# A change to a kernel

A Trainium2 kernel in raw Bass. Each change is traced through the code before it is run; then its result is given, and at the end why.

## The inputs

From the reference program:

~~~python
kernel_name = 'mk_conv_attn_hybrid_d4_conv_nchw512_r2_e3ce12'
~~~

The reference program's inputs, by name, type and shape:

~~~text
x: float32 [4, 256, 32, 32]
L0_conv_g_w: float32 [1, 256]
L0_conv_g_b: float32 [1]
L0_conv_theta_w: float32 [1, 256]
L0_conv_theta_b: float32 [1]
L0_conv_phi_w: float32 [1, 256]
L0_conv_phi_b: float32 [1]
L0_conv_w_w: float32 [256, 1]
L0_conv_w_b: float32 [256]
L0_conv_bn_gamma: float32 [256]
L0_conv_bn_beta: float32 [256]
L0_conv_bn_mean: float32 [256]
L0_conv_bn_var: float32 [256]
L0_conv_fc1_w: float32 [32, 256]
L0_conv_fc2_w: float32 [256, 32]
L1_conv_Wq: float32 [256, 256]
L1_conv_Wkv: float32 [512, 256]
L1_conv_Wo: float32 [256, 256]
L1_conv_bo: float32 [256]
L2_attn_ip_w: float32 [256, 256]
L2_attn_ip_b: float32 [256]
L2_attn_fw_ln_g: float32 [2, 256]
L2_attn_fw_ln_b: float32 [2, 256]
L2_attn_fw_slow_w: float32 [2, 776, 256]
L2_attn_fw_out_w: float32 [2, 256, 256]
L2_attn_ff_ln_g: float32 [256]
L2_attn_ff_ln_b: float32 [256]
L2_attn_ff_w1: float32 [1024, 256]
L2_attn_ff_b1: float32 [1024]
L2_attn_ff_w2: float32 [256, 1024]
L2_attn_ff_b2: float32 [256]
L2_ffn_input_patterns: float32 [1024, 256]
L2_ffn_process_input_weights: float32 [512, 1024]
L2_ffn_process_values: float32 [512, 128]
L2_ffn_output_input_weights: float32 [1024, 128]
L2_ffn_output_patterns: float32 [1024, 256]
L3_attn_w_qkv: float32 [256, 768]
L3_attn_conv_w: float32 [8, 8]
L3_attn_conv_b: float32 [8]
L3_attn_bn_gamma: float32 [8]
L3_attn_bn_beta: float32 [8]
L3_attn_w_out: float32 [256, 256]
L3_attn_b_out: float32 [256]
L3_ffn_w1: float32 [8, 256, 512]
L3_ffn_b1: float32 [8, 512]
L3_ffn_w2: float32 [8, 512, 256]
L3_ffn_b2: float32 [8, 256]
L3_ffn_wg: float32 [256, 8]
L3_ffn_bg: float32 [8]
~~~

## The kernel

This version passes the check below. Parts that the changes do not touch are left out, as marked.

~~~python
from contextlib import ExitStack
import concourse.bass as bass
from concourse import mybir
ALU = mybir.AluOpType
ACT = mybir.ActivationFunctionType
AX = mybir.AxisListType
F32 = mybir.dt.float32
P = 128
B, C, HW = 4, 256, 1024
T = B * HW
CH = C // P
GROUP = 512
NG = T // GROUP
TILE = 128
NT = T // TILE
HEADS, DH = 8, 32
# ... lines 17 to 28 left out
    def mark(self, ins):
        ins.then_inc(self.sem, 1)
        self.n += 1
    def sync(self):
        self.eng.wait_ge(self.sem, self.n)
    def done(self, ins):
        ins.then_inc(self.sem, 1)
        self.n += 1
        self.eng.wait_ge(self.sem, self.n)
# ... lines 38 to 42 left out
class Core:
# ... lines 44 to 51 left out
        self.bank = [self.psum[:, i, :] for i in range(8)]
    def sb(self, name, shape, ctx=None):
        return (ctx or self.ctx).enter_context(self.nc.sbuf_tensor(name, shape, F32))
# ... lines 55 to 58 left out
    def credit(eng, sem, n):
        eng.sem_inc(sem, n)
# ... lines 61 to 64 left out
    def const(self, name, lo=0, hi=P):
        return self.K[lo:hi, CONST[name], :]
# ... lines 67 to 72 left out
def load_stage(k):
    nc, d = k.nc, k.d
    s = k.sem("s_loaded")
    with nc.Block() as block:
        @block.sync
        def _(sp):
            sp.dma_start(k.K[:, :, :], d["const"]).then_inc(s, 16)
# ... lines 80 to 85 left out
def conv_stage(k):
# ... lines 87 to 89 left out
    with ExitStack() as ctx:
        sb = lambda n, s: k.sb(n, s, ctx)
# ... lines 92 to 100 left out
        inv = sb("c_inv", [P, 4, CH])
# ... lines 102 to 119 left out
        s_w, s_map, s_th, s_pool, s_fc1, s_hid, s_fc2, s_exp, s_gst, s_gavg, s_gvar, s_gsd, s_pg, s_img = (
            k.sem("s_c_" + n) for n in "w map th pool fc1 hid fc2 exp gst gavg gvar gsd pg img".split())
        s_var, s_std, s_vps, s_vm, s_ops, s_om, s_dch = (
            k.sem("s_c_" + n) for n in "var std vps vm ops om dch".split())
        bank = k.bank
        with nc.Block() as block:
# ... lines 126 to 134 left out
            def _(pe):
# ... lines 136 to 159 left out
                for src, w, sig, base, ready in ((pg, wv, s_vps, 0, None), (vm, wo, s_ops, 4, s_vm)):
                    if ready is not None:
                        pe.wait_ge(ready, 4)
                    for o in range(CH):
                        for n in range(2):
# ... lines 165 to 169 left out
                            mm.then_inc(sig, 1)
            @block.scalar
            def _(act):
                act.wait_ge(s_w, 96)
                act.wait_ge(s_var, 1)
                act.activation(inv[:, 1, :], inv[:, 0, :], ACT.Sqrt).then_inc(s_std, 1)
                with act.Fori(0, B) as b:
# ... lines 177 to 186 left out
                    act.activation(gate[:, 0, :], bank[7][:, 0:CH], ACT.Exp, scale=-1.0).then_inc(s_exp, 1)
                    act.wait_ge(s_gvar, b + 1)
                    act.activation(gv[:, 2, :], gv[:, 1, :], ACT.Sqrt).then_inc(s_gsd, 1)
                for sig, ready, dst, base in ((s_vm, s_vps, vm, 0), (s_om, s_ops, om, 4)):
                    for o in range(CH):
                        for n in range(2):
                            act.wait_ge(ready, 2 * o + n + 1)
                            act.activation(dst[:, o, 2 * n:2 * n + 2, :].rearrange("p b w -> p (b w)"),
                                           bank[base + 2 * o + n][:, 0:2 * W * W], ACT.Copy).then_inc(sig, 1)
            @block.vector
            def _(dve):
# ... lines 198 to 200 left out
                dve.tensor_scalar(inv[:, 0, :], vec("bn_var"), EPS, None, ALU.add).then_inc(s_var, 1)
# ... lines 202 to 210 left out
                with dve.Fori(0, B) as b:
# ... lines 212 to 224 left out
                    dve.tensor_tensor(pooled[:, :], pooled[:, :], inv[:, 3, :], ALU.add).then_inc(s_pool, 1)
# ... lines 226 to 273 left out
def norm_stage(k, name, src, dst, gain=None, shift=None):
    nc = k.nc
    HALF = NG // 2
    with ExitStack() as ctx:
# ... lines 278 to 282 left out
        s_zero, s_eps, s_mean, s_cen, s_sq, s_msq, s_std, s_rstd, s_bc, s_out, s_shift = (
            k.sem(f"s_{name}_{n}") for n in "zero eps mean cen sq msq std rstd bc out shift".split())
        bank = k.bank
        at = lambda ap, g: ap[:, :, GROUP * g:GROUP * g + GROUP]
        both = lambda ap: ap.unsqueeze(1).broadcast_to([P, CH, GROUP])
        with nc.Block() as block:
            @block.gpsimd
            def _(pool):
                pool.memset(eps[:, :], EPS)
                pool.memset(pick[:, :], 0.0).then_inc(s_zero, 1)
                pool.wait_ge(s_zero, 1)
                pool.memset(pick[:, HALF - 1:HALF], 1.0 / C).then_inc(s_eps, 1)
            @block.tensor
            def _(pe):
# ... lines 297 to 311 left out
                def spread(g):
                    pe.wait_ge(s_rstd, g // HALF + 1)
                    if g >= 3:
                        pe.wait_ge(s_out, g - 2)
                    r = g % HALF
                    pe.matmul(bank[5 + g % 3], k.const("ident")[0:HALF, r:r + 1].broadcast_to([HALF, P]),
                              rstd[:, g // HALF, :], start=True, stop=True).then_inc(s_bc, 1)
# ... lines 319 to 332 left out
            def _(act):
                k.load_table(act, ACT.Sqrt)
                act.wait_ge(s_eps, 1)
                def square(g):
# ... lines 337 to 339 left out
                    act.activation(sq[:, g % 3, :, :], at(dst, g), ACT.Square).then_inc(s_sq, 1)
# ... lines 341 to 344 left out
                def move(g):
                    if shift is not None:
                        act.wait_ge(s_out, g + 1)
                        for h in range(CH):
                            to = at(dst, g)[:, h, :]
                            act.activation(to, to, ACT.Identity, bias=k.vec(shift, h)).then_inc(s_shift, 1)
# ... lines 351 to 361 left out
            def _(dve):
                def centre(g):
                    dve.wait_ge(s_mean, g + 1)
                    dve.tensor_tensor(at(dst, g), at(src, g), both(bank[g % 3]), ALU.subtract).then_inc(s_cen, 1)
# ... lines 366 to 368 left out
                def scale(g):
                    dve.wait_ge(s_bc, g + 1)
                    dve.wait_ge(s_cen, g + 1)
                    if gain is None:
                        dve.tensor_tensor(at(dst, g), at(dst, g), both(bank[5 + g % 3]), ALU.mult).then_inc(s_out, 1)
                    else:
                        for h in range(CH):
                            to = at(dst, g)[:, h, :]
# ... lines 377 to 390 left out
def dense_stage(k, name, w_dram, src, dst, bias=None, add=False):
    nc = k.nc
    with ExitStack() as ctx:
        w = k.sb(f"{name}_w", [P, CH, C], ctx)
        s_w, s_mm, s_out = (k.sem(f"s_{name}_{n}") for n in "w mm out".split())
        bank = k.bank
        with nc.Block() as block:
# ... lines 398 to 413 left out
            def _(dve):
                k.credit(dve, s_out, 4)
                with dve.Fori(0, NG // 2) as i:
                    for u in range(2):
                        for o in range(CH):
                            dve.wait_ge(s_mm, i * 4 + 2 * u + o + 1)
                            to = dst[:, o, bass.ds(i * 2 * GROUP + u * GROUP, GROUP)]
# ... lines 421 to 429 left out
def ffn_stage(k, H, Y):
# ... lines 431 to 433 left out
    with ExitStack() as ctx:
# ... lines 435 to 438 left out
        s_w, s_up, s_relu, s_down, s_out = (k.sem(f"s_ff_{n}") for n in "w up relu down out".split())
        bank = k.bank
        with nc.Block() as block:
# ... lines 442 to 476 left out
            def _(dve):
                k.credit(dve, s_out, 4)
                with dve.Fori(0, NG // 2) as i:
                    for u in range(2):
                        for o in range(CH):
                            dve.wait_ge(s_down, i * 4 + 2 * u + o + 1)
                            to = Y[:, o, bass.ds(i * 2 * GROUP + u * GROUP, GROUP)]
# ... lines 484 to 487 left out
def fast_weight_stage(k, layer, H):
    nc, d = k.nc, k.d
    n_ = f"fw{layer}"
    HG = 4
    QKN = 2 * C
    with ExitStack() as ctx:
        sb = lambda n, s: k.sb(f"{n_}_{n}", s, ctx)
        w = sb("w", [P, CH, 3 * C + HEADS])
        stage = sb("stage", [P, CH, TILE])
        mx = sb("mx", [P, 16]); sm = sb("sm", [P, 16]); rs = sb("rs", [P, 16])
        dif = sb("dif", [P, QKN]); ex = sb("ex", [P, QKN])
        q = sb("q", [P, C]); kk = sb("kk", [P, 4, C])
        eb = sb("eb", [P, 3, HEADS])
# ... lines 501 to 519 stand in the diff
        rows = lambda c: slice(32 * c, 32 * c + 32)
        flat = lambda ap: ap.rearrange("p h j -> p (h j)")
        def bodies(body, eng, start=None):
            for i in range(-1, 4):
                body(i, i % 4, i + 1 < NT, i >= 0, i >= 1, i >= 2)
            with eng.Fori(1, NT // 4 - 1) as j:
                if start:
# ... lines 527 to 533 left out
        def since(i, n):
            return not isinstance(i, int) or i >= n
        with nc.Block() as block:
# ... lines 537 to 539 left out
            @block.gpsimd
            def _(pool):
                off = k.const("off")[:, 0:DH].unsqueeze(1).broadcast_to([P, HEADS, DH])
                def body(i, a, nxt, ch, so, rc):
                    if nxt:
                        pool.wait_ge(s_proj, i + 2)
                        pool.tensor_copy(stage[:, :, :], H[:, :, bass.ds((i + 1) * TILE, TILE)]).then_inc(s_staged, 1)
# ... lines 547 to 556 stand in the diff
            @block.tensor
            def _(pe):
                def project(i):
                    pe.wait_ge(s_staged, i + 1)
                    for b, (lo, hi) in ((0, (0, QKN)), (1, (QKN, 3 * C + HEADS))):
                        for h in range(CH):
                            mm = pe.matmul(bank[b][:, 0:hi - lo], stage[:, h, :], w[:, h, lo:hi],
                                           start=(h == 0), stop=(h == CH - 1))
                    mm.then_inc(s_proj, 1)
                def turn(i, a):
                    pe.wait_ge(s_qk, i + 1)
                    if since(i, 2):
                        pe.wait_ge(s_ptc, i - 1)
                    for c in range(2):
                        to = slice(P * c, P * c + P)
                        pe.transpose(bank[3][:, P * c:P * c + P], q[:, to], k.const("ident"))
                        pe.transpose(bank[3][:, C + P * c:C + P * c + P], kk[:, a, to], k.const("ident"))
                        mm = pe.transpose(bank[4][:, to], rhs[:, a % 2, 1, to], k.const("ident"))
                    mm.then_inc(s_tr, 1)
                def gram(a, half, sig):
                    for g in range(2):
                        for c in range(4):
                            for jb in range(2):
                                j = 2 * half + jb
                                at = 96 * (2 * g + half)
# ... lines 582 to 597 stand in the diff
                    mm.then_inc(s_pt, 1)
                def through_state(a, c):
                    for g in range(2):
                        at = slice(P * g + 32 * c, P * g + 32 * c + 32)
                        mm = pe.matmul(bank[6][rows(c), P * g:P * g + P], pkt[:, a % 2, at], M[:, g, :],
                                       start=True, stop=True)
                    mm.then_inc(s_ra, 1)
                def with_state(a, c):
                    for g in range(2):
                        for j in range(4):
                            pe.matmul(bank[7][rows(j), P * g + 32 * c:P * g + 32 * c + 32], M[rows(j), g, rows(j)],
                                      tr[rows(j), a, 1, g, rows(c)], start=(c == 0 and g == 0), stop=False)
                    for g in range(2):
                        for j in range(4):
                            at = P * g + 32 * j
                            mm = pe.matmul(bank[6][rows(j), C + at:C + at + 32], kk[rows(c), a, at:at + 32],
                                           U[rows(c), at:at + 32], start=True, stop=True)
                    mm.then_inc(s_rm, 1)
                def inside(a):
                    for g in range(2):
                        for j in range(HG):
                            hd = HG * g + j
                            mm = pe.matmul(bank[7][rows(j), P * g:P * g + P], U[:, DH * hd:DH * hd + DH],
                                           intra[:, a, 4 * (hd % 2) + hd // 2, :], start=False, stop=(g == 1))
                    mm.then_inc(s_intra, 1)
# ... lines 623 to 642 stand in the diff
                        pe.sem_inc(s_go, 1)
                        with_state(ra, 0)
                    if ch:
# ... lines 646 to 662 stand in the diff
                        with_state(ra, 1)
                    if nxt:
# ... lines 665 to 708 stand in the diff
                        with_state(ra, 3)
                        pe.wait_ge(s_in, r + 1)
                        inside(ra)
                pe.wait_ge(s_w, 16)
                k.credit(pe, s_proj, 1)
                bodies(body, pe)
            @block.scalar
            def _(act):
                def spread(to, of, scale, sig):
                    for c in range(4):
                        last = act.activation(to[rows(c), :, rows(c)], of[rows(c), :, :], ACT.Copy, scale=scale)
                    last.then_inc(sig, 1)
# ... lines 721 to 733 stand in the diff
                        spread(intra[:, a], qm, 1.0, s_in)
                    if nxt:
                        act.wait_ge(s_dif, i + 2)
# ... lines 737 to 754 stand in the diff
                            act.wait_ge(s_rm, i * 4 - 8)
                        act.activation(tr[:, (a + 1) % 4, 0, :, :], bank[4][:, 0:C].rearrange("p (g t) -> p g t", g=2),
                                       ACT.Copy)
# ... lines 758 to 769 stand in the diff
            @block.vector
            def _(dve):
                own = Steps(dve, s_dch)
                groups = lambda ap: ap.rearrange("p (g e) -> p g e", e=DH)
# ... lines 774 to 780 stand in the diff
                    dve.tensor_tensor(groups(dif[:, :]), groups(bank[0][:, :]), wide(mx[:, :], 16),
                                      ALU.subtract).then_inc(s_dif, 1)
                def sums(i):
                    dve.wait_ge(s_exp, i + 1)
                    own.mark(dve.tensor_reduce(sm[:, :], groups(ex[:, :]), AX.X, ALU.add))
                    own.done(dve.tensor_scalar(eb[:, 1, :], eb[:, 0, :], 1.0, None, ALU.add))
                    own.mark(dve.reciprocal(rs[:, :], sm[:, :]))
                    own.done(dve.reciprocal(eb[:, 2, :], eb[:, 1, :]))
                def softmax(i, a):
                    u = a % 2
                    if since(i, 1):
                        dve.wait_ge(s_tr, i)
                    own.mark(dve.tensor_tensor(groups(q[:, :]), groups(ex[:, 0:C]), wide(rs[:, 0:HEADS], HEADS), ALU.mult))
                    own.mark(dve.tensor_tensor(groups(kk[:, a, :]), groups(ex[:, C:QKN]), wide(rs[:, HEADS:16], HEADS),
# ... lines 795 to 799 left out
                def lower(i):
# ... lines 801 to 810 left out
                    dve.sem_inc(s_bg, 1)
                    own.mark(dve.tensor_tensor(l8[:, :, :], bg[:, :, :], small(1, HEADS), ALU.mult))
                    own.done(dve.tensor_tensor(z1[:, :, :], small(2, HEADS), l8t[:, :, :], ALU.subtract))
                    dve.sem_inc(s_l8, 1)
                def causal(i):
                    if since(i, 1):
                        dve.wait_ge(s_in, i)
                    for b in range(2):
                        own.mark(dve.tensor_tensor(qm[:, 4 * b:4 * b + 4, :], four(b)[:, :, 1, :], small(3, 4), ALU.mult))
                    own.sync()
                    dve.sem_inc(s_qm, 1)
                def corrected(r, a, c):
                    dve.wait_ge(s_ra, r * 4 + c + 1)
                    dve.tensor_tensor(U[rows(c), :], pu[rows(c), a % 2, :], bank[6][rows(c), 0:C],
                                      ALU.subtract).then_inc(s_u, 1)
                def state(r, c):
# ... lines 827 to 850 stand in the diff
                    if rc:
                        if since(r, 1):
                            dve.wait_ge(s_m, r * 5)
                            dve.wait_ge(s_intra, r)
                        dve.tensor_scalar(M[:, :, :], M[:, :, :], keep[:, bass.ds(r, 1)], None,
# ... lines 856 to 875 stand in the diff
                        corrected(r, ra, 2)
                    if nxt:
# ... lines 878 to 890 stand in the diff
                        state(r, 3)
                own.mark(dve.memset(keep[:, :], 1.0))
                own.sync()
                own.mark(dve.memset(keep[:, 0:NT:TPI], 0.0))
                own.mark(dve.memset(M[:, :, :], 0.0))
                own.mark(dve.memset(bank[6][:, C:2 * C], 0.0))
# ... lines 897 to 908 left out
def fast_weight_layer(k, H):
    with ExitStack() as ctx:
        Y = k.sb("Y", [P, CH, T], ctx)
# ... lines 912 to 922 left out
def pattern_stage(k, H, unsure):
# ... lines 924 to 932 left out
    with ExitStack() as ctx:
        sb = lambda n, s: k.sb(f"pt_{n}", s, ctx)
# ... lines 935 to 947 left out
        first = sb("first", [P, 2, 6])
# ... lines 949 to 951 left out
        at = sb("at", [P, 2]); mine = sb("mine", [P, 2, 8]); best = sb("best", [P, 2, 8]); kth = sb("kth", [P, 2, 2])
# ... lines 953 to 958 left out
        bank, psum = k.bank, k.psum
        flat = lambda ap: ap.rearrange("p b n -> p (b n)")
# ... lines 961 to 978 left out
        with nc.Block() as block:
            @block.sync
            def _(sp):
# ... lines 982 to 985 left out
                for to, n in ((w_proc, "pt_proc"), (w_val, "pt_val"), (w_out, "pt_out")):
                    sp.dma_start(to[:, :, :], d[n]).then_inc(s_w, 16)
# ... lines 988 to 1028 left out
            def _(pe):
# ... lines 1030 to 1039 left out
                def turn(s, u, b, chunks):
                    j = s - 3
                    pe.wait_ge(s_k, n_kept(j, u))
                    for c in range(chunks):
                        mm = pe.transpose(bank[b + c // 4][:, P * (c % 4):P * (c % 4) + P],
                                          acts[:, lane(j), u, P * c:P * c + P], k.const("ident"))
                    mm.then_inc(s_t, 1)
# ... lines 1047 to 1077 left out
                def to_result(s):
# ... lines 1079 to 1085 left out
                    for u in range(2):
# ... lines 1087 to 1091 left out
                        mm.then_inc(s_y, 1)
# ... lines 1093 to 1106 left out
            def _(act):
# ... lines 1108 to 1115 left out
                def turned_copy(s, u):
                    act.wait_ge(s_t, n_turn(s, u))
                    kind = turned(s)
                    if kind == PROC:
                        act.activation(flat(keptT[:, u, 0:N_PROC // P, :]), bank[6 + u], ACT.Copy).then_inc(s_tc, 1)
                    else:
                        b = (2, 0)[u] if kind == IN else (2, 6)[u]
                        act.activation(flat(keptT[:, u, :, :]), flat(psum[:, b:b + 2, :]), ACT.Copy).then_inc(s_tc, 1)
# ... lines 1124 to 1146 left out
                def aggregated(s, u):
                    j = s - 3
                    act.wait_ge(s_ag, n_of_layer(j, u))
                    act.activation(agg[:, u, :], bank[2 + u][:, 0:TILE], ACT.Copy).then_inc(s_agc, 1)
                def result(s, u):
                    j = s - 3
                    act.wait_ge(s_y, n_of_layer(j, u))
                    n = tile(j, u)
                    act.activation(H[:, :, TILE * n:TILE * n + TILE],
                                   bank[2 + 4 * u][:, 0:CH * TILE].rearrange("p (h t) -> p h t", h=CH),
                                   ACT.Copy).then_inc(s_yc, 1)
# ... lines 1158 to 1284 left out
def search_stage(k, H):
# ... lines 1286 to 1289 left out
    with ExitStack() as ctx:
        sb = lambda n, s: k.sb(f"ps_{n}", s, ctx)
# ... lines 1292 to 1302 left out
        (s_w, s_staged, s_a, s_g, s_k, s_t, s_tc, s_p, s_gp, s_top, s_ex, s_kp, s_tp, s_tpc, s_ag, s_agc,
         s_o, s_go, s_ko, s_to, s_toc, s_y, s_x, s_dch) = (k.sem(f"s_ps_{n}") for n in (
             "w staged a g k t tc p gp top ex kp tp tpc ag agc o go ko to toc y x dch").split())
        bank, psum = k.bank, k.psum
        with nc.Block() as block:
            @block.sync
            def _(sp):
                for to, n in ((w_in, "pt_in"), (w_proc, "pt_proc"), (w_val, "pt_val"), (w_out, "pt_out")):
                    sp.dma_start(to[:, :, :], d[n]).then_inc(s_w, 16)
# ... lines 1312 to 1318 left out
            def _(pe):
                pe.wait_ge(s_w, 80)
                k.credit(pe, s_a, 1)
                with pe.Fori(0, NT) as i:
                    pe.wait_ge(s_staged, i + 1)
                    pe.wait_ge(s_go, i + 1)
# ... lines 1325 to 1333 left out
                    mm.then_inc(s_t, 1)
# ... lines 1335 to 1362 left out
                    mm.then_inc(s_y, 1)
            @block.scalar
            def _(act):
                flat = lambda ap: ap.rearrange("p b n -> p (b n)")
                k.credit(act, s_go, 1)
                with act.Fori(0, NT) as i:
                    act.wait_ge(s_a, i + 2)
                    act.activation(acts[:, :], flat(psum[:, 0:2, :]), ACT.Gelu).then_inc(s_g, 1)
                    act.wait_ge(s_t, i + 1)
                    act.activation(flat(keptT[:, :, :]), flat(psum[:, 2:4, :]), ACT.Copy).then_inc(s_tc, 1)
# ... lines 1373 to 1377 left out
                    act.activation(flat(keptT[:, 0:4, :]), bank[5], ACT.Copy).then_inc(s_tpc, 1)
                    act.wait_ge(s_ag, i + 1)
                    act.activation(agg[:, :], bank[6][:, 0:TILE], ACT.Copy).then_inc(s_agc, 1)
                    act.wait_ge(s_o, i + 1)
                    act.activation(acts[:, :], flat(psum[:, 0:2, :]), ACT.Gelu).then_inc(s_go, 1)
                    act.wait_ge(s_to, i + 1)
                    act.activation(flat(keptT[:, :, :]), flat(psum[:, 2:4, :]), ACT.Copy).then_inc(s_toc, 1)
            @block.vector
            def _(dve):
# ... lines 1387 to 1395 left out
                with dve.Fori(0, NT) as i:
# ... lines 1397 to 1410 left out
                    dve.wait_ge(s_go, i + 2)
# ... lines 1412 to 1414 left out
                    dve.wait_ge(s_y, i + 1)
# ... lines 1416 to 1419 left out
def head_mixing_stage(k, H):
# ... lines 1421 to 1428 left out
    with ExitStack() as ctx:
        sb = lambda n, s: k.sb(f"hm_{n}", s, ctx)
# ... lines 1431 to 1457 left out
        bank, psum = k.bank, k.psum
        flat2 = lambda ap: ap.rearrange("p b n -> p (b n)")
        with nc.Block() as block:
# ... lines 1461 to 1470 left out
            def _(pool):
# ... lines 1472 to 1477 left out
                def weights(b, i, u):
                    pool.wait_ge(s_rinv, b * TI + i + 1)
                    pool.tensor_tensor(mix[:, u, :], kron[:, :, :].rearrange("p g n -> p (g n)"),
                                       rinv[:, u:u + 1].broadcast_to([P, HEADS * QT_]), ALU.mult).then_inc(s_mix, 1)
# ... lines 1482 to 1498 left out
            def _(pe):
# ... lines 1500 to 1503 left out
                with pe.Fori(0, B) as b:
# ... lines 1505 to 1559 left out
                    def turn(i, u, free=True):
                        pe.wait_ge(s_cp, b * TI + i + 2)
                        if free:
                            pe.wait_ge(s_ac, b * TI + i)
                        for m in range(MT):
                            mm = pe.transpose(bank[6 + m // 4][:, P * (m % 4):P * (m % 4) + P],
                                              Aq[:, u, P * m:P * m + P], k.const("ident"))
                        mm.then_inc(s_t, 1)
# ... lines 1568 to 1610 left out
            def _(act):
                k.load_table(act, ACT.Exp)
                with act.Fori(0, B) as b:
# ... lines 1614 to 1621 left out
                    def keep(i, u, fresh=False):
                        act.wait_ge(s_aq, b * TI + i + 1)
                        if not fresh:
                            act.wait_ge(s_t, b * TI + i - 1)
                            act.wait_ge(s_run, b * TI + i)
                            act.wait_ge(s_sq, b * TI + i - 1)
                        act.activation(Aq[:, u, :], flat2(psum[:, 4:6, :]), ACT.Copy).then_inc(s_cp, 1)
                    for pr in range(NPAIR):
                        act.wait_ge(s_q, b * 8 + 2 * pr + 2)
                        act.activation(q[:, pr, 512:HW], bank[2 * pr + 1], ACT.Copy, scale=SCALE).then_inc(s_q_act, 1)
                    for pr in range(NPAIR):
                        act.wait_ge(s_k, b * 4 + pr + 1)
                        act.activation(kt[:, pr, :], bank[pr], ACT.Copy).then_inc(s_k_ev, 1)
# ... lines 1635 to 1658 left out
            def _(dve):
                own = Steps(dve, s_pch)
                dve.wait_ge(s_w, 112)
                dve.tensor_tensor(kron[:, :, :], k.const("mkron").rearrange("p (g n) -> p g n", g=HEADS),
                                  wcol[:, :].unsqueeze(2).broadcast_to([P, HEADS, QT_]), ALU.mult).then_inc(s_kron, 1)
                dve.memset(sums[:, :], 0.0).then_inc(s_run, 1)
                dve.wait_ge(s_run, 1)
                with dve.Fori(0, B) as b:
# ... lines 1667 to 1670 left out
                    def inverse(i, u):
                        dve.wait_ge(s_ex, b * TI + i + 1)
                        dve.reciprocal(rinv[:, u:u + 1], rsum[:, u:u + 1]).then_inc(s_rinv, 1)
# ... lines 1674 to 1678 left out
                    def evacuate(i, t):
                        dve.wait_ge(s_t, b * TI + i + 1)
# ... lines 1681 to 1743 left out
                for h in range(CH):
                    for b in range(B):
                        to = H[:, h, HW * b:HW * b + HW]
# ... lines 1747 to 1749 left out
def expert_stage(k, H):
# ... lines 1751 to 1756 left out
    S = NS * NH
# ... lines 1758 to 1760 left out
    with ExitStack() as ctx:
        sb = lambda n, s: k.sb(f"ex_{n}", s, ctx)
# ... lines 1763 to 1766 left out
        before = sb("before", [P, P])
        zero = sb("zero", [P, C])
# ... lines 1769 to 1776 left out
        at = ctx.enter_context(nc.sbuf_tensor("ex_at", [P, 2, NT], U32))
# ... lines 1778 to 1782 left out
        got = sb("got", [P, 4, 2, C]); acc = sb("acc", [P, 2, C])
# ... lines 1784 to 1789 left out
        s_x, s_st, s_got = ([k.sem(f"s_ex_{n}{r}") for r in range(4)] for n in ("x", "st", "got"))
        bank = k.bank
# ... lines 1792 to 1796 left out
        with nc.Block() as block:
            @block.sync
            def _(sp):
                for to, n in ((wg[:, :, :], "ex_wg"), (bg[:, :], "ex_bg"), (num[:, :], "ex_num"),
                              (before[:, :], "ex_before")):
                    sp.dma_start(to, d[n]).then_inc(s_w, 16)
                sp.wait_ge(s_zero, 1)
# ... lines 1804 to 1857 left out
            def _(pe):
# ... lines 1859 to 1893 left out
                def turn(s, u):
                    pe.wait_ge(s_h, s + 1)
                    for f in range(FT):
                        mm = pe.transpose(bank[4 + u][:, P * f:P * f + P], hs[:, u, P * f:P * f + P], k.const("ident"))
                    mm.then_inc(s_turn, 1)
# ... lines 1899 to 1963 left out
            def _(dve):
# ... lines 1965 to 2031 left out
                def spread(s, u):
                    dve.wait_ge(s_xt, s + 1)
                    dve.tensor_copy(xt[:, u, :, :], bank[u][:, 0:C].rearrange("p (h n) -> p h n", h=CH)).then_inc(s_xtc, 1)
# ... lines 2035 to 2037 left out
                def result(s, j, r, first):
                    e = dve.value_load(owner[0:1, bass.ds(s, 1)], min_val=0, max_val=E - 1)
                    dve.wait_ge(s_down, s + 1)
                    if not first:
                        dve.wait_ge(s_st[r], j * 16)
                    dve.tensor_tensor(ys[:, r, :], bank[6][:, 0:C], b2[:, bass.ds(e, 1), :].rearrange("p e c -> p (e c)"),
                                      ALU.add).then_inc(s_y, 1)
# ... lines 2045 to 2052 left out
                def add(i):
                    dve.wait_ge(s_fold, i + 1)
                    to = X[:, :, bass.ds(i * P, P)]
# ... lines 2056 to 2090 left out
def pattern_layer(k, H):
    with ExitStack() as ctx:
        unsure = k.sb("unsure", [P, 2], ctx)
        flag = ctx.enter_context(k.nc.sbuf_tensor("flag", [1, 1], mybir.dt.int32))
# ... lines 2095 to 2097 left out
        rows = k.nc.values_load(flag[:, :], min_val=0, max_val=2 ** 20)
# ... lines 2099 to 2115 left out
def program(nc, d, out):
    with ExitStack() as ctx:
# ... lines 2118 to 2120 left out
        H = k.sb("H", [P, CH, T])
# ... lines 2122 to 2145 left out
def layout(inputs):
# ... lines 2147 to 2149 left out
    rows = lambda w: w.reshape(w.shape[0] // P, P, w.shape[1]).transpose(1, 0, 2)
# ... lines 2151 to 2215 left out
def kernel(**inputs):
# ... lines 2217 to 2225 left out
    got = run_bass_kernel_spmd(nc, [arrays], core_ids=[0]).results[0]["out_y"]
    return got.reshape(B, C, 32, 32)
~~~

## The check

Each version is built for the chip and then run in the instruction-level simulator with its race detector on. The run must end, and the outputs must be finite and agree with the reference within bounds. A version can fail by a data race, a semaphore race, a deadlock, NaN or inf, wrong values, a read of memory that it has not written, or a refusal by the build. The simulator fills memory that was never written with NaN and refuses most reads of bytes that still belong to an earlier tile. The race detector takes semaphore waits and drains, with what follows from them, as order. Queue order serves between TensorE's matmuls and transposes, except in the row-tile case below; on another engine it does not order a compute instruction's write after an earlier compute instruction's read, whatever the distance. It also counts as data races, when nothing orders them, two engines on one PSUM bank and 32-partition quadrant, reads included; two matmuls from different row tiles of one tiling mode into one bank and quadrant; and two Pool instructions in which different Q7 cores both read or both write the same 16 partitions, the cores being counted from each operand's start partition. A wait on an engine's compute instruction covers its earlier compute instructions. Most reads of SBUF or PSUM bytes last written under another tensor's name are refused, padding included.

## Change 1, to the kernel above

~~~diff
--- before.py
+++ after.py
@@ -501,19 +501,19 @@
         rhs = sb("rhs", [P, 2, 2, C])
         tr = sb("tr", [P, 4, 3, 2, TILE])
         compact = lambda n: sb(n, [P, HEADS, DH])
-        l8, l8t, bg, loff, qm, z1, z2, tt, z3, l2 = (
-            compact(n) for n in "l8 l8t bg loff qm z1 z2 tt z3 l2".split())
-        z3x, ntx = (sb(n, [P, HEADS, P]) for n in ("z3x", "ntx"))
-        r0, rk = sb("r0", [P, HEADS, 2, DH]), sb("rk", [P, HEADS, 2, DH])
+        l8, l8t, bg, loff, qm, z1, z2, tt, z3, l2, zn, nz, s1, inv = (
+            compact(n) for n in "l8 l8t bg loff qm z1 z2 tt z3 l2 zn nz s1 inv".split())
+        nn = sb("nn", [P, 2, HEADS, DH])
+        invx = sb("invx", [P, HEADS, P])
         pu = sb("pu", [P, 2, C]); pk = sb("pk", [P, C]); pkt = sb("pkt", [P, 2, C])
         U = sb("U", [P, C])
         intra = sb("intra", [P, 4, HEADS, P])
         keep = sb("keep", [P, NT])
         M = sb("M", [P, 2, P])
-        names = ("w zero staged proj dif exp qk tr trc ga gb bg l8 qm lo in t l2 tt z nt zx y r0 ap rk pu pt ptc "
-                 "ra u rm m intra fin go dch").split()
+        names = ("w zero staged proj dif exp qk tr trc ga gb bg l8 qm lo in t l2 tt z na zt nn zn nb s1 nz nc inv ix "
+                 "ap pu pt ptc ra u rm m intra fin go dch").split()
         (s_w, s_zero, s_staged, s_proj, s_dif, s_exp, s_qk, s_tr, s_trc, s_ga, s_gb, s_bg, s_l8, s_qm, s_lo, s_in,
-         s_t, s_l2, s_tt, s_z, s_nt, s_zx, s_y, s_r0, s_ap, s_rk, s_pu, s_pt, s_ptc,
+         s_t, s_l2, s_tt, s_z, s_na, s_zt, s_nn, s_zn, s_nb, s_s1, s_nz, s_nc, s_inv, s_ix, s_ap, s_pu, s_pt, s_ptc,
          s_ra, s_u, s_rm, s_m, s_intra, s_fin, s_go, s_dch) = (k.sem(f"s_{n_}_{n}") for n in names)
         bank = k.bank
         TPI = HW // TILE
@@ -547,10 +547,9 @@
                     if ch:
                         pool.wait_ge(s_bg, i + 1)
                         if since(i, 1):
-                            pool.wait_ge(s_t, i * 5)
+                            pool.wait_ge(s_na, i * 2)
                         pool.tensor_tensor(loff[:, :, :], bg[:, :, :], off, ALU.mult).then_inc(s_lo, 1)
-                for to in (z3x, ntx):
-                    pool.memset(to[:, :, :], 0.0).then_inc(s_zero, 1)
+                pool.memset(invx[:, :, :], 0.0).then_inc(s_zero, 1)
                 for a in range(4):
                     pool.memset(intra[:, a, :, :], 0.0).then_inc(s_zero, 1)
                 bodies(body, pool)
@@ -582,16 +581,20 @@
                                 mm = pe.matmul(bank[jb][rows(c), at:at + 96], tr[rows(j), a, 2, g, rows(c)],
                                                tr[rows(j), a, :, g, rows(c)], start=True, stop=True)
                     mm.then_inc(sig, 1)
-                def product(left, right):
+                def product(b, at, left, right, sig):
                     for n in range(HEADS):
-                        for b in range(4):
-                            mm = pe.matmul(bank[5][rows(b), DH * n:DH * n + DH], right[rows(b), n, :], left[rows(b), n, :],
-                                           start=True, stop=True)
-                    mm.then_inc(s_t, 1)
-                def solve(by, of, sig):
+                        for c in range(4):
+                            mm = pe.matmul(bank[b][rows(c), at + DH * n:at + DH * n + DH], right[rows(c), n, :],
+                                           left(rows(c), n), start=True, stop=True)
+                    mm.then_inc(sig, 1)
+                of = lambda m: lambda r, n: m[r, n, :]
+                one = lambda r, n: k.const("small")[r, 2 * DH:3 * DH]
+                def solve(a):
                     for n in range(HEADS):
-                        mm = pe.matmul(bank[2][:, 64 * n:64 * n + 64], by[:, n, :], of(n), start=True, stop=True)
-                    mm.then_inc(sig, 1)
+                        hd = DH * (2 * (n % 4) + n // 4)
+                        mm = pe.matmul(bank[2][:, 64 * n:64 * n + 64], invx[:, n, :], rhs[:, a % 2, :, hd:hd + DH],
+                                       start=True, stop=True)
+                    mm.then_inc(s_ap, 1)
                 def turn_keys():
                     for g in range(2):
                         mm = pe.transpose(bank[4][:, C + P * g:C + P * g + P], pk[:, P * g:P * g + P], k.const("ident"))
@@ -623,20 +626,20 @@
                 def body(i, a, nxt, ch, so, rc):
                     s, r = i - 1, i - 2
                     sa, ra = (a - 1) % 4, (a - 2) % 4
-                    given = lambda n: rhs[:, sa % 2, :, DH * (2 * (n % 4) + n // 4):DH * (2 * (n % 4) + n // 4) + DH]
-                    first = lambda n: r0[:, n, :, :]
-                    later = lambda n: rk[:, n, :, :]
                     if rc:
                         pe.wait_ge(s_ptc, r + 1)
                         pe.wait_ge(s_m, r * 5 + 1)
                         through_state(ra, 0)
-                    if so:
-                        pe.wait_ge(s_zx, s + 1)
-                        solve(z3x, given, s_y)
                     if ch:
                         pe.wait_ge(s_trc, i + 1)
                         pe.sem_inc(s_go, 1)
                         gram(a, 0, s_ga)
+                    if so:
+                        pe.wait_ge(s_nn, s + 1)
+                        pe.wait_ge(s_zn, s + 1)
+                        pe.sem_inc(s_go, 1)
+                        product(5, 0, of(nn[:, 0]), nn[:, 1], s_nb)
+                        product(2, C, of(zn), nn[:, 0], s_nb)
                     if rc:
                         pe.wait_ge(s_fin, r + 1)
                         pe.wait_ge(s_u, r * 4 + 1)
@@ -646,17 +649,18 @@
                         pe.wait_ge(s_ga, i + 1)
                         pe.sem_inc(s_go, 1)
                         gram(a, 1, s_gb)
-                    if so:
-                        pe.wait_ge(s_nt, s + 1)
-                        pe.wait_ge(s_r0, s + 1)
-                        solve(ntx, first, s_ap)
                     if rc:
                         pe.wait_ge(s_m, r * 5 + 2)
                         through_state(ra, 1)
+                    if so:
+                        pe.wait_ge(s_s1, s + 1)
+                        pe.wait_ge(s_nz, s + 1)
+                        pe.sem_inc(s_go, 1)
+                        product(2, 0, of(s1), nz, s_nc)
                     if ch:
                         pe.wait_ge(s_l8, i + 1)
                         pe.sem_inc(s_go, 1)
-                        product(l8, l8t)
+                        product(5, 0, of(l8), l8t, s_t)
                     if rc:
                         pe.wait_ge(s_u, r * 4 + 2)
                         pe.sem_inc(s_go, 1)
@@ -665,44 +669,43 @@
                         if ch:
                             pe.wait_ge(s_qm, i + 1)
                         project(i + 1)
-                    if so:
-                        pe.wait_ge(s_rk, s * 2 + 1)
-                        solve(ntx, later, s_ap)
                     if ch:
                         pe.wait_ge(s_l2, i + 1)
                         pe.sem_inc(s_go, 1)
-                        product(z1, l2)
+                        product(5, 0, of(z1), l2, s_t)
                     if rc:
                         pe.wait_ge(s_m, r * 5 + 3)
                         through_state(ra, 2)
+                    if so:
+                        pe.wait_ge(s_ix, s + 1)
+                        solve(sa)
                     if ch:
                         pe.wait_ge(s_z, i * 2 + 1)
                         pe.sem_inc(s_go, 1)
-                        product(z2, l2)
+                        product(5, 0, of(z2), l2, s_t)
                     if rc:
                         pe.wait_ge(s_u, r * 4 + 3)
                         pe.sem_inc(s_go, 1)
                         with_state(ra, 2)
-                    if so:
-                        pe.wait_ge(s_rk, s * 2 + 2)
-                        solve(ntx, later, s_ap)
                     if ch:
                         pe.wait_ge(s_tt, i + 1)
                         pe.sem_inc(s_go, 1)
-                        product(tt, l2)
+                        product(5, 0, of(tt), l2, s_t)
                     if rc:
                         pe.wait_ge(s_m, r * 5 + 4)
                         through_state(ra, 3)
                     if so:
                         pe.wait_ge(s_pu, s + 1)
                         turn_keys()
+                    if nxt:
+                        turn(i + 1, (a + 1) % 4)
                     if ch:
                         pe.wait_ge(s_z, i * 2 + 2)
                         pe.wait_ge(s_lo, i + 1)
                         pe.sem_inc(s_go, 1)
-                        product(z3, loff)
-                    if nxt:
-                        turn(i + 1, (a + 1) % 4)
+                        product(2, 0, one, z3, s_zt)
+                        product(5, 0, of(z3), loff, s_na)
+                        product(5, C, of(loff), z3, s_na)
                     if rc:
                         pe.wait_ge(s_u, r * 4 + 4)
                         pe.sem_inc(s_go, 1)
@@ -721,13 +724,17 @@
                 def body(i, a, nxt, ch, so, rc):
                     s, r = i - 1, i - 2
                     if so:
-                        act.wait_ge(s_y, s + 1)
+                        act.wait_ge(s_nb, s * 2 + 2)
+                        act.activation(flat(nz[:, :, :]), bank[2][:, C:2 * C], ACT.Copy).then_inc(s_nz, 1)
+                    if ch:
+                        act.wait_ge(s_t, i * 4 + 1)
+                        act.activation(flat(l2[:, :, :]), bank[5][:, 0:C], ACT.Copy).then_inc(s_l2, 1)
+                    if so:
+                        act.wait_ge(s_inv, s + 1)
                         if since(s, 1):
-                            act.wait_ge(s_pu, s)
-                        act.activation(r0[:, :, :, :].rearrange("p n y e -> p (n y e)"), bank[2], ACT.Copy).then_inc(s_r0, 1)
+                            act.wait_ge(s_ap, s)
+                        spread(invx, inv, 1.0, s_ix)
                     if ch:
-                        act.wait_ge(s_t, i * 5 + 1)
-                        act.activation(flat(l2[:, :, :]), bank[5][:, 0:C], ACT.Copy).then_inc(s_l2, 1)
                         act.wait_ge(s_qm, i + 1)
                         if since(i, 4):
                             act.wait_ge(s_intra, i - 3)
@@ -737,18 +744,13 @@
                         act.activation(ex[:, :], dif[:, :], ACT.Exp)
                         act.activation(eb[:, 0, :], bank[1][:, C:C + HEADS], ACT.Exp, scale=-1.0).then_inc(s_exp, 1)
                     if ch:
-                        act.wait_ge(s_t, i * 5 + 3)
+                        act.wait_ge(s_t, i * 4 + 3)
                         act.activation(flat(tt[:, :, :]), bank[5][:, 0:C], ACT.Copy).then_inc(s_tt, 1)
                     if so:
                         act.wait_ge(s_pt, s + 1)
                         if since(s, 2):
                             act.wait_ge(s_ra, s * 4 - 4)
                         act.activation(pkt[:, (a - 1) % 2, :], bank[4][:, C:2 * C], ACT.Copy).then_inc(s_ptc, 1)
-                    if ch:
-                        act.wait_ge(s_z, i * 2 + 2)
-                        spread(z3x, z3, 1.0, s_zx)
-                        act.wait_ge(s_t, i * 5 + 5)
-                        spread(ntx, bank[5][:, 0:C].rearrange("p (h j) -> p h j", j=DH), -1.0, s_nt)
                     if nxt:
                         act.wait_ge(s_tr, i + 2)
                         if since(i, 3):
@@ -758,12 +760,18 @@
                         act.activation(tr[:, (a + 1) % 4, 1:3, :, :],
                                        bank[3][:, :].rearrange("p (y g t) -> p y g t", y=2, g=2),
                                        ACT.Copy).then_inc(s_trc, 1)
+                    if ch:
+                        act.wait_ge(s_zt, i + 1)
+                        act.activation(flat(zn[:, :, :]), bank[2][:, 0:C], ACT.Copy).then_inc(s_zn, 1)
+                        act.wait_ge(s_na, i * 2 + 2)
+                        act.activation(nn[:, :, :, :].rearrange("p y h j -> p (y h j)"), bank[5], ACT.Copy,
+                                       scale=-1.0).then_inc(s_nn, 1)
                     if rc:
                         act.wait_ge(s_intra, r + 1)
                         act.activation(H[:, :, bass.ds(r * TILE, TILE)], bank[7][:, 0:C].rearrange("p (g t) -> p g t", g=2),
                                        ACT.Copy).then_inc(s_fin, 1)
                 k.load_table(act, ACT.Exp)
-                act.wait_ge(s_zero, 6)
+                act.wait_ge(s_zero, 5)
                 k.credit(act, s_fin, 1)
                 bodies(body, act)
                 act.wait_ge(s_fin, NT + 1)
@@ -774,7 +782,7 @@
                 wide = lambda ap, n: ap.unsqueeze(2).broadcast_to([P, n, DH])
                 four = lambda b: bank[b][:, 0:384].rearrange("p (n t j) -> p n t j", n=4, t=3)
                 small = lambda n, m: k.const("small")[:, DH * n:DH * n + DH].unsqueeze(1).broadcast_to([P, m, DH])
-                result = bank[5][:, 0:C].rearrange("p (h j) -> p h j", j=DH)
+                result = lambda b: bank[b][:, 0:C].rearrange("p (h j) -> p h j", j=DH)
                 def less_max(i):
                     dve.wait_ge(s_proj, i + 2)
                     own.done(dve.tensor_reduce(mx[:, :], groups(bank[0][:, :]), AX.X, ALU.max))
@@ -827,24 +835,27 @@
                     dve.wait_ge(s_rm, r * 4 + c + 1)
                     dve.tensor_tensor(M[:, :, :], M[:, :, :], bank[6][:, C:2 * C].rearrange("p (g j) -> p g j", g=2),
                                       ALU.add).then_inc(s_m, 1)
-                def solution(s, it):
-                    dve.wait_ge(s_ap, s * 3 + it + 1)
-                    dve.tensor_tensor(rk[:, :, :, :].rearrange("p n y e -> p (n y e)"), bank[2],
-                                      r0[:, :, :, :].rearrange("p n y e -> p (n y e)"), ALU.add).then_inc(s_rk, 1)
+                def series(s):
+                    dve.wait_ge(s_nb, s * 2 + 1)
+                    own.done(dve.tensor_tensor(s1[:, :, :], result(5), nn[:, 0], ALU.add))
+                    dve.tensor_tensor(s1[:, :, :], s1[:, :, :], small(2, HEADS), ALU.add).then_inc(s_s1, 1)
+                def inverse(s):
+                    dve.wait_ge(s_nc, s + 1)
+                    if since(s, 1):
+                        dve.wait_ge(s_ix, s)
+                    dve.tensor_tensor(inv[:, :, :], result(2), z3[:, :, :], ALU.add).then_inc(s_inv, 1)
                 def solved(s, a):
-                    dve.wait_ge(s_ap, s * 3 + 3)
+                    dve.wait_ge(s_ap, s + 1)
                     if since(s, 1):
                         dve.wait_ge(s_pt, s)
                     got = bank[2].rearrange("p (b m y e) -> p b m y e", b=2, m=4, y=2)
-                    was = r0[:, :, :, :].rearrange("p (b m) y e -> p b m y e", b=2)
                     for n, to in enumerate((pu[:, a % 2, :], pk[:, :])):
-                        own.mark(dve.tensor_tensor(to.rearrange("p (m b e) -> p b m e", m=4, b=2),
-                                                   got[:, :, :, n, :], was[:, :, :, n, :], ALU.add))
+                        own.mark(dve.tensor_copy(to.rearrange("p (m b e) -> p b m e", m=4, b=2), got[:, :, :, n, :]))
                     own.sync()
                     dve.sem_inc(s_pu, 1)
                 def factor(i, n, to, before):
-                    dve.wait_ge(s_t, i * 5 + n)
-                    dve.tensor_tensor(to[:, :, :], result, before[:, :, :], ALU.add).then_inc(s_z, 1)
+                    dve.wait_ge(s_t, i * 4 + n)
+                    dve.tensor_tensor(to[:, :, :], result(5), before[:, :, :], ALU.add).then_inc(s_z, 1)
                 def body(i, a, nxt, ch, so, rc):
                     s, r = i - 1, i - 2
                     sa, ra = (a - 1) % 4, (a - 2) % 4
@@ -856,20 +867,20 @@
                                           ALU.mult).then_inc(s_m, 1)
                         corrected(r, ra, 0)
                         state(r, 0)
+                    if so:
+                        series(s)
                     if ch:
                         lower(i)
-                    if so:
-                        solution(s, 0)
                     if rc:
                         corrected(r, ra, 1)
+                    if so:
+                        inverse(s)
                     if ch:
                         causal(i)
                     if rc:
                         state(r, 1)
                     if nxt:
                         less_max(i + 1)
-                    if so:
-                        solution(s, 1)
                     if ch:
                         factor(i, 2, z2, z1)
                     if rc:
@@ -878,13 +889,11 @@
                         sums(i + 1)
                     if rc:
                         state(r, 2)
+                    if so:
+                        solved(s, sa)
                     if nxt:
                         softmax(i + 1, (a + 1) % 4)
-                    if so:
-                        solved(s, sa)
                     if ch:
-                        if since(i, 1):
-                            dve.wait_ge(s_y, i)
                         factor(i, 4, z3, z2)
                     if rc:
                         corrected(r, ra, 3)
~~~

### Trace

1. The diff, hunk by hunk.
 - Allocations: z3x, ntx, r0, rk go; zn, nz, s1, inv, nn, invx come. Names lose nt, zx, y, r0, rk and gain na, zt, nn, zn, nb, s1, nz, nc, inv, ix.
 - Pool: loff waits `s_na, i * 2`; one invx memset replaces two.
 - PE helpers: `product(b, at, left, right, sig)`; `solve` uses invx once, bank 2.
 - PE body: new products on banks 2 and 5, `turn` moved before the last products.
 - ScalarE: copies nz, zn, nn; spread of inv; `s_zero` 5; s_t stride 4.
 - VectorE: `series`, `inverse`, `solved` by copy and moved before softmax; `s_y` wait gone.

2. Names and space. The names give 16+18+8 = 42 strings and the tuple lists the same 42 in the same order. Five more semaphores than before; how `k.sem` recycles is left out. Bytes per partition: removed 2·4096 + 2·2048 = 12288; added 4·1024 + 2048 + 4096 = 10240. SBUF use shrinks.

3. Is the algebra the same? A product gives right^T·left. z3 is Z^T, since `solve(z3x)` used it as lhsT. `product(2,0,one,z3)` = z3^T·I = Z, where small slot 2 is the identity already used in `z1 = small(2) - l8t`. Bank 5 gets loff^T·z3 = N^T and z3^T·loff = N; scale -1 gives nn0 = -N^T, nn1 = -N. Then nn1^T·nn0 = (N²)^T, so s1 = (I-N+N²)^T. nz = nn0^T·zn = -NZ. nz^T·s1 = ((I-N+N²)(-NZ))^T, and adding z3 gives ((I-N+N²-N³)Z)^T. The old three iterations with ntx also reached N³. `solve` takes invx as lhsT, so the transpose is undone. Head order `2*(n%4)+n//4` is that of the old `given`. Values agree.

4. Counts. s_t per trip: l8, z1, z2, tt = 4. For i=0 the waits are 1 (l2), 2 (z2), 3 (tt), 4 (z3); for i=5 they are 21 to 24. s_na: two per trip, ScalarE waits 2i+2. s_nb: two per s; VectorE waits 2s+1 (bank 5), ScalarE 2s+2 (bank 2). s_ap, s_nc, s_ix, s_inv: one each. s_zero: 1+4 = 5.

5. Does bank 5 ever have two users? Product nn waits `s_nn, s+1`, after ScalarE read the whole bank. VectorE `series` reads; PE waits s_s1 before the l8 product. l8 → l2 copy → z1 product after s_l2 → factor 2 → z2 product after s_z 2i+1 → tt copy → tt product after s_tt → factor 4 → final products after s_z 2i+2. Each link is a wait, so the chain is closed.

6. Bank 2 now serves both products and solve. zt is written after PE waited `s_pu, s+1`, which follows VectorE's reads in `solved`; for i=0 there is no earlier use. zn copy, then `s_zn` gates the C half. nz copy, then `s_nz` gates `product(2,0,of(s1),nz)`. VectorE reads in `inverse`; solve waits s_ix, reached only after ScalarE waited s_inv. `solved` waits s_ap. Closed.

7. Row tiles: a product uses row tile c and writes quadrant c only, so two row tiles never meet in one bank and quadrant. Solve uses all rows and is separated by waits. The Trainium skill's PSUM page says first_mm clears bits, not data; each product is a single start matmul, so the column halves do not harm one another.

8. Could z3 be overwritten early? `inverse(s)` reads it on VectorE and `factor(i, 4, z3, z2)` writes it later on the same queue, which orders nothing. Between them `solved` waits s_ap s+1; solve followed s_ix, which followed s_inv. PE's reads of z3 finished before s_nc. So the deleted `s_y` wait is not needed.

9. rhs is the sharp point: solve reads rhs[(a-1)%2], the slot softmax(i+1) fills at (a+1)%2. Solve now comes in mid-trip. `solved(s, sa)` now precedes softmax on VectorE and waits `s_ap, s + 1`, so the write comes after the read.

10. Other SBUF reuse. nn(i) is written after ScalarE waited s_nb 2s+2 and s_inv, which covers PE and series. zn: s_nb. nz: the prior s_inv covers s_nc. s1: VectorE waited the prior s_nc. inv: `s_ix, s`. invx: `s_ap, s`, with zeros from Pool before s_zero 5. loff: na 2i covers both products of i-1. bg: the visible order comes through PE, which waited s_lo of i-1 before gram i; the waits inside `lower` are left out but unchanged. pk: `s_pt, s`. l2 and tt: their s_t waits cover older PE reads.

11. Series RAW: `own.done` stands between the two writes of s1. One more step enters the counter; its loop reset is left out, and this step is marked and waited like the others. z3 RAW in `inverse` is covered by s_nc, since PE waited s_z.

12. Deadlock, a middle trip. PE: through 0, gram 0, nn/zn (made last trip), products, with 0, gram 1, through 1, then s_s1 (series needs only nb) and s_nz. VectorE: series, lower (needs gram 1, already issued), corrected 1, inverse (nc), causal, state 1, less_max, factor 2, corrected 2, sums, state 2, solved, softmax, factor 4. ScalarE: nz, l2, ix, in, exp, tt, ptc, tr copies, zn, nn. PE solve needs ix, which needs l2 and inv, both earlier. turn_keys needs pu; turn needs softmax, which follows solved; factor 4 needs tt, before turn_keys. The final products need factor 4, which needs no turn. No cycle.

13. Edges. i=-1 only stages and projects. i=0 has no so part, so bank 2 is first written by zt over 0:256, the range zn reads. At i=NT so runs without ch: nn and zn of NT-1 exist, and solve and turn_keys complete. At NT+1 only rc remains.

14. Operands: `tensor_copy` from PSUM to SBUF in three free dims; `result(2)` plus z3 has one PSUM input; `nn[:, 0]` is [P,8,32], matching `result(5)`. Pool touches SBUF only. All legal.

15. Weighing: the riskiest new access is solve's late read of rhs, closed by `dve.wait_ge(s_ap, s + 1)` ahead of softmax; next is z3, closed by the same wait. What remains is the left-out semaphore allocation and counter code. The forecast is a pass.

Verdict before the run: it passes the check (chance of passing: 87 in 100).

### Result

The version passed the check. It also gave the right result on a Trainium2 chip.

## Why change 1 passed

A near version failed with a data race:

~~~text
RaceCondition: Single-core race (core 0)
WRITE(fw0_rhs) without proper synchronization with prior op READ(fw0_rhs) which is PE instruction #669, but this WRITE is only synchronized with PE instructions through #668.
Prior Instruction I-1593 :  PE Matmult wait:S[s_fw0_ix]>=1 out=[dt.float32@psum_set+1024:[[4096, 128], [1, 64]]] in=[dt.float32@fw0_rhs_set:[[1024, 128], [256, 2], [1, 32]], dt.float32@fw0_invx_set:[[1024, 128], [1, 128]]] start_tensor_calc=True stop_tensor_calc=True tile_size=(128, 128) tile_position=(0, 0) 
[cut]
~~~

From that version to this one:

~~~diff
--- before.py
+++ after.py
@@ -890,8 +890,8 @@
                     if rc:
                         state(r, 2)
+                    if so:
+                        solved(s, sa)
                     if nxt:
                         softmax(i + 1, (a + 1) % 4)
-                    if so:
-                        solved(s, sa)
                     if ch:
                         factor(i, 4, z3, z2)
~~~

The easiest place to break is `rhs`. In the new order `solve(a)` reads `rhs[:, a % 2, :, hd:hd + DH]` in the middle of the trip, for slot `sa`, which is (a-1)%4. In the same trip `softmax(i + 1, (a + 1) % 4)` fills the slot of the same parity. Here `solved(s, sa)` stands before `softmax` on VectorE, and its first line is `dve.wait_ge(s_ap, s + 1)`. `solve` raises `s_ap` on its last matmul, and a wait on an engine's compute instruction covers its earlier compute instructions, so every read of `rhs` is finished before the write.

The near version had the same two calls in the other order. Its message names a write to `fw0_rhs` against PE instruction #669, a matmul that waits `s_fw0_ix` >= 1 and reads `fw0_rhs` and `fw0_invx`: the first matmul of `solve` for s = 0. VectorE was ordered with PE only through #668. The last PE wait before `softmax` there was likely `factor(i, 2, z2, z1)`, whose product is issued just ahead of `solve`. In the kernel before the change, `rhs` was read by `solve(z3x, given, s_y)` early in the trip, and VectorE's `s_ap` wait in `solution(s, 0)` covered it. The deciding rule, that waits give the order, comes from the check's statement and the message.

The trace in hindsight. The forecast was right. Step 9 decided it: it found the shared parity of the `rhs` slot and named the `s_ap` wait that now precedes `softmax`. The near version's race is exactly that hazard. Step 13 is false in "i=-1 only stages and projects": with `nxt` true that trip also runs `less_max`, `sums`, `softmax`, the exponentials and `turn(0, 0)`. This does not touch the conclusion. The recounts of names (42), bytes (12288 removed, 10240 added) and semaphore values hold. Steps 2, 10 and 11 left the code of `k.sem`, the waits inside `lower` and the counter's loop reset open, as these lines are left out. The passing run settles them for the check, and the right result on the chip agrees.

To carry over. When a read of a double-buffered slot moves later in a software-pipelined trip, check that the engine refilling that slot has a wait that covers that read (on its own semaphore or, for example, on a later compute instruction of the reading engine) before the refill, and not merely somewhere later in the same trip.
